# A change to a kernel

A Trainium2 kernel in Tile. Each change is traced through the code before it is run; then its result is given, and at the end why.

## The inputs

From the reference program:

~~~python
kernel_name = 'mk_gnn_preln_d1_gnn_r8_719f78'
~~~

The reference program's inputs, by name, type and shape:

~~~text
x: float32 [12500, 128]
src: int32 [212500]
dst: int32 [212500]
edge_attr_128: float32 [212500, 128]
edge_weight1: float32 [212500, 1]
L0_gnn_Wq: float32 [128, 128]
L0_gnn_bq: float32 [128]
L0_gnn_Wk: float32 [128, 128]
L0_gnn_bk: float32 [128]
L0_gnn_Wv: float32 [128, 128]
L0_gnn_bv: float32 [128]
L0_gnn_Wo: float32 [128, 128]
L0_gnn_bo: float32 [128]
L0_gnn_lam: float32 []
~~~

## The kernel

This version passes the check below. Parts that the changes do not touch are left out, as marked.

~~~python
from contextlib import ExitStack
import concourse.bass as bass
import concourse.tile as tile
from concourse import mybir
from concourse._compat import with_exitstack
F32 = mybir.dt.float32
BF = mybir.dt.bfloat16
I32 = mybir.dt.int32
AF = mybir.ActivationFunctionType
ALU = mybir.AluOpType
AX = mybir.AxisListType
PSUM = bass.MemoryType.PSUM
DRAM = bass.MemoryType.DRAM
HEADS = 8
# ... lines 15 to 20 left out
def general_path(ctx: ExitStack, tc: tile.TileContext, x, src, dst, edge_attr,
                              edge_weight, Wq, bq, Wk, bk, Wv, bv, Wo, bo, lam, out):
    nc = tc.nc
    N, F = x.shape
    E = src.shape[0]
    P = 128
    NH = -(-N // P)
# ... lines 28 to 32 left out
    B = 4
# ... lines 34 to 40 left out
    consts = ctx.enter_context(tc.tile_pool(name="consts", bufs=1))
# ... lines 42 to 52 left out
    nc.vector.tensor_scalar(ident_hi, ident, float(P), None, op0=ALU.mult)
    earlier = consts.tile([P, P], F32, name="earlier")
    nc.vector.tensor_scalar(earlier, jp, 0.0, None, op0=ALU.is_lt)
    later = consts.tile([P, P], F32, name="later")
    nc.vector.tensor_scalar(later, jp, 0.0, None, op0=ALU.is_gt)
    slots = consts.tile([P, P], BF, name="slots")
    nc.gpsimd.iota(slots, pattern=[[1, P]], base=0, channel_multiplier=0,
                   allow_small_or_imprecise_dtypes=True)
# ... lines 61 to 67 left out
    end = consts.tile([P, NH], F32, name="end")
# ... lines 69 to 105 left out
    with tc.tile_pool(name="prep", bufs=1) as prep:
# ... lines 107 to 120 left out
        nc.sync.dma_start(lam_sb, lam[None, :].to_broadcast([P, 1]))
        nc.gpsimd.tensor_tensor(att, weight, lam_sb.to_broadcast([P, J + 1]), op=ALU.pow)
# ... lines 123 to 135 left out
    with tc.tile_pool(name="node", bufs=2) as node, \
            tc.tile_pool(name="node_ps", bufs=2, space=PSUM) as node_ps, \
# ... lines 138 to 175 left out
        nc.tensor.matmul(before_ps, later, upto[:, NH - 1:NH], start=True, stop=True)
        before = hist.tile([P, 1], F32, name="before", bufs=1)
        nc.vector.tensor_copy(before, before_ps)
        nc.vector.tensor_scalar(end, upto, before, None, op0=ALU.add)
        nc.vector.tensor_sub(start, end, degree)
    def to_rows(pool, at, shape, name):
        p = shape[0]
        a = pool.tile([P] + shape[1:], I32, name=name + "_a")
        b = pool.tile([P] + shape[1:], I32, name=name + "_b")
        c = pool.tile([P] + shape[1:], I32, name=name + "_c")
# ... lines 186 to 192 left out
    with tc.tile_pool(name="work", bufs=3) as work, \
            tc.tile_pool(name="tables", bufs=3) as tables, \
            tc.tile_pool(name="edge_ps", bufs=1, space=PSUM) as edge_ps:
        whole = edge_attr[:J * P, :].rearrange("(p j) f -> p j f", p=P)
        table = start
        for j, nb, p in groups:
            ea = work.tile([P, B, F], F32, name="ea", bufs=4)
# ... lines 200 to 213 left out
            for b in range(nb):
# ... lines 215 to 217 left out
                nc.tensor.matmul(same_ps[:p, b, :p], lo_b[:p, j + b:j + b + 1].to_broadcast([p, p]),
                                 ident_b[:p, :p], start=True, stop=False)
                nc.tensor.matmul(same_ps[:p, b, :p], hi_b[:p, j + b:j + b + 1].to_broadcast([p, p]),
# ... lines 221 to 225 left out
            at = work.tile([P, 2, B], F32, name="at")
# ... lines 227 to 230 left out
                same = work.tile([P, P], F32, name="same", bufs=2)
# ... lines 232 to 243 left out
            eT_ps = edge_ps.tile([P, B, P], F32, name="eT_ps", bufs=2)
            for b in range(nb):
                nc.tensor.transpose(eT_ps[:, b, :p], ea[:p, b, :], ident[:p, :p])
            eT = work.tile([P, B, P], F32, name="eT", bufs=2)
            nc.scalar.copy(eT[:, :nb, :p], eT_ps[:, :nb, :p])
            k_ps = edge_ps.tile([P, B, F], F32, name="k_ps", bufs=2)
            nc.tensor.matmul(k_ps[:p, :nb, :], ones[:, :p], bk_row[:, :nb, :], start=True, stop=False)
            for b in range(nb):
                nc.tensor.matmul(k_ps[:p, b, :], eT[:, b, :p], wk, start=False, stop=(b == nb - 1))
            prod = work.tile([P, B, 3, F], F32, name="prod", bufs=2)
            nc.vector.tensor_mul(prod[:p, :nb, 0:2, :], qq[:p, :nb, :, :],
                                 k_ps[:p, :nb, None, :].to_broadcast([p, nb, 2, F]))
            nc.vector.tensor_mul(prod[:p, :nb, 2, :], qq[:p, :nb, 0, :], qq[:p, :nb, 1, :])
            line = work.tile([P, B, R], F32, name="line")
            nc.vector.tensor_reduce(line[:p, :nb, :LOG],
                                    prod[:p, :nb].rearrange("p b i (h d) -> p b (i h) d", d=DIM),
                                    AX.X, ALU.add)
            nc.scalar.copy(line[:p, :nb, ATT], att[:p, j:j + nb])
            nc.scalar.copy(line[:p, :nb, DST:],
                           dst_f[:p, j:j + nb, None].to_broadcast([p, nb, R - DST]))
# ... lines 264 to 274 left out
    with tc.tile_pool(name="scan", bufs=2) as scan, \
# ... lines 276 to 278 left out
        for s in range(NS):
            ls = scan.tile([P, 4, C, R], F32, name="ls", bufs=3)
            nc.sync.dma_start(ls.rearrange("p g c r -> p g (c r)"), lists[s])
            for c0 in range(0, C, NB):
# ... lines 283 to 285 left out
                for to, lo, n in ((logit, 0, R), (weight, ATT, 1), (node_id, DST, 1)):
                    nc.gpsimd.tensor_copy(
                        to.rearrange("p c (g r) -> p g c r", g=4),
                        ls[:, :, c0:c0 + NB, lo:lo + n].to_broadcast([P, 4, NB, R]))
# ... lines 290 to 338 left out
    with tc.tile_pool(name="ends", bufs=1) as ends, \
# ... lines 340 to 344 left out
        some = ends.tile([P, NH], F32, name="some")
        nc.vector.tensor_scalar(some, degree, 0.0, None, op0=ALU.is_gt)
        for g in range(4):
# ... lines 348 to 350 left out
            nc.vector.tensor_scalar(e_g, end, float((g + 1) * Q), None, op0=ALU.min)
# ... lines 352 to 356 left out
        for lo in range(0, NH, NFIN):
# ... lines 358 to 365 left out
            for g in range(4):
                m_g = st[:, :, g, 0:LOG]
                nc.vector.tensor_add(m_g, m_g,
                                     pen[:, g, part, None].to_broadcast([P, NFIN, LOG]))
# ... lines 370 to 391 left out
            nc.vector.tensor_mul(score, score,
                                 some[:, part, None].to_broadcast([P, NFIN, HEADS]))
            h = fin.tile([P, NFIN, F], F32, name="h")
            nc.vector.tensor_mul(h.rearrange("p n (h d) -> p (n h) d", d=DIM),
                                 v_sb[:, part, :].rearrange("p n (h d) -> p (n h) d", d=DIM),
                                 score.rearrange("p n h -> p (n h)")[:, :, None]
                                 .to_broadcast([P, NFIN * HEADS, DIM]))
# ... lines 399 to 420 left out
def ordered_path(ctx: ExitStack, tc: tile.TileContext, flag, x, src, dst, edge_attr, edge_weight,
                 Wq, bq, Wk, bk, Wv, bv, Wo, bo, lam, out):
    nc = tc.nc
    N, F = x.shape
    E = src.shape[0]
    P = 128
    NI = -(-N // P)
    NP = P * NI
    BE, JN = 512, 4
# ... lines 430 to 432 left out
    G = T - 1
# ... lines 434 to 436 left out
    EL = E - (NB - 1) * BE
# ... lines 438 to 454 left out
        of = parts_of(u)
# ... lines 456 to 478 left out
    def pin(inst):
        engine = str(inst.ins.engine)
        if engine in pinned:
            tc.add_manual_dep(inst.ins, pinned[engine], mybir.DependencyInfo(
                mybir.DependencyClass.NoSync, mybir.DependencyReason.DATA), reason="in order")
        pinned[engine] = inst.ins.name
        return inst
    consts = ctx.enter_context(tc.tile_pool(name="consts", bufs=1))
    jp = consts.tile([P, P], I32, name="jp")
    pin(nc.gpsimd.iota(jp, pattern=[[1, P]], base=0, channel_multiplier=-1))
    ident = consts.tile([P, P], F32, name="ident")
    pin(nc.vector.tensor_scalar(ident, jp, 0.0, None, op0=ALU.is_equal))
# ... lines 491 to 493 left out
    pin(nc.scalar.dma_start(bk_all, bk[None, :].to_broadcast([P, F])))
    pin(nc.scalar.dma_start(bq_all, bq[None, :].to_broadcast([P, F])))
# ... lines 496 to 502 left out
    pin(nc.gpsimd.iota(threes, pattern=[[3, W]], base=0, channel_multiplier=-1,
                   allow_small_or_imprecise_dtypes=True))
    nc.vector.tensor_scalar(threes, threes, 0.0, None, op0=ALU.is_le)
    nc.vector.tensor_reduce(third, threes, AX.X, ALU.add)
    before = consts.tile([P, 1], F32, name="before")
# ... lines 508 to 512 left out
    bv3, bo3 = [b3[:, i, None, :].to_broadcast([3, JN, F]) for i in (0, 2)]
    bk_lead = b3[:, 1, None, 0::DIM].to_broadcast([3, JN, HEADS])
# ... lines 515 to 540 left out
    end = S * G
    edges = ctx.enter_context(ExitStack())
    gath = edges.enter_context(tc.tile_pool(name="gath", bufs=QQ))
    load = edges.enter_context(tc.tile_pool(name="load", bufs=2))
    sources = {}
    def load_sources(t):
        if t < G:
            sources[t] = load.tile([P, S, JN], I32, name="sources", bufs=IDX)
            pin(nc.sync.dma_start(
                sources[t], src[:end * BE].rearrange("(s b p j) -> p s b j", s=S, b=G, p=P)[:, :, t, :]))
# ... lines 551 to 555 left out
    qqs, st, eas, behind, base_v = {}, {}, {}, {}, {}
# ... lines 557 to 559 left out
    def fetch(t):
        if t >= T:
            return
        at, part = block_rows(t)
        relb = None
        if t < G:
            relb = load.tile([K3, S, BE], BF, name="relb")
            pin(nc.sync.dma_start(relb, rel_d[part].rearrange("(s b) e -> s b e", b=G)
                                  [None, :, at, :].to_broadcast([K3, S, BE])))
        far = load.tile([R, BE + 1], BF, name="far", bufs=4)
        lo = t * BE
        of = bass.AP(far_d.tensor, far_d.offset + lo, [[G * BE, S], [0, H3], [1, BE + 1]])
# ... lines 572 to 580 left out
    def fetch_rows(t, of=range(S)):
# ... lines 582 to 588 left out
    def fetch_edges(g):
        if g < end:
            ea = eas[g] = load.tile([P, JN * F], F32, name="ea", bufs=EDGES)
            pin(nc.sync.dma_start(
                ea, edge_attr[:end * BE, :].rearrange("(s b p j) f -> p s b (j f)", s=S, b=G, p=P)
                [:, g % S, g // S, :]))
    ohs = {}
    def one_hots(g):
        if g < end:
# ... lines 598 to 602 left out
    def gather(g, held=None):
        if g < end:
            qq = qqs[g] = firsts[g] if g < FIRST else gath.tile([P, JN, F], F32, name="qq")
# ... lines 606 to 616 left out
    def raw_rectify(g):
        for j in range(JN):
            row = qqs[g][:, j, :]
# ... lines 620 to 622 left out
    def fetch_few():
        few["i"] = consts.tile([EL, 2], I32, name="few_i")
        for i, t in enumerate((src, dst)):
            pin(nc.sync.dma_start(few["i"][:, i:i + 1], t[end * BE:, None]))
    def gather_few():
        rows = gath.tile([P, JN, F], F32, name="qq")[:EL]
        few["q"], few["ea"] = rows[:, 0:2, :], rows[:, 2, :]
        pin(nc.sync.dma_start(few["ea"], edge_attr[end * BE:, :]))
# ... lines 631 to 656 left out
        pin(nc.scalar.activation(of, sq, AF.Sqrt, bias=eps, scale=1.0 / F))
# ... lines 658 to 661 left out
    with tc.tile_pool(name="prep", bufs=1) as prep, \
            tc.tile_pool(name="node", bufs=2) as node, \
            tc.tile_pool(name="prep_ps", bufs=2, space=PSUM) as prep_ps, \
            tc.tile_pool(name="node_ps", bufs=3, space=PSUM) as node_ps:
# ... lines 666 to 694 left out
        pin(nc.sync.dma_start(lam_sb, lam[None, :].to_broadcast([RW, 1])))
# ... lines 696 to 725 left out
        with tc.If(lam_v != 0x3F800000):
            nc.gpsimd.tensor_tensor(weight, weight, lam_sb.to_broadcast([RW, RC]), op=ALU.pow)
        def turn_edges(of, to, which=range(RB)):
# ... lines 729 to 738 left out
            return prep.tile([P, RC], BF, name="of", tag="of")[:RW]
        due = places.bitcast(F32)
        pin(nc.gpsimd.iota(due, pattern=[[RATE, T], [START, S]], base=0, channel_multiplier=0,
                           allow_small_or_imprecise_dtypes=True))
        def near_due():
            offset = prep.tile([1, T, S], F32, name="offset", tag="terms")
# ... lines 745 to 775 left out
        def bring_to_size():
            small = room[:, 3 * F:3 * F + 8 * HEADS].rearrange("p (i h) -> p i h", h=HEADS)
            top, low, size, square, side, lead, half, scale = [small[:, i] for i in range(8)]
# ... lines 779 to 784 left out
            pin(nc.vector.tensor_mul(heads_of(v), heads_of(bk_all),
                                     top[:, :, None].to_broadcast([P, HEADS, DIM])))
# ... lines 787 to 789 left out
            mirror.update(v=v, w=w, size=size, length=low, side=side, lead=lead, half=half, sums=small[:, 4:6])
        def reflect():
# ... lines 792 to 802 left out
            v_both = v[:, None, :].to_broadcast([P, 2, F])
# ... lines 804 to 806 left out
            pin(nc.vector.tensor_mul(along.rearrange("p (i h) -> p i h", i=2), along.rearrange("p (i h) -> p i h", i=2),
                                     half[:, None, :].to_broadcast([P, 2, HEADS])))
            for i in range(2):
                pin(nc.vector.tensor_mul(heads_of(w[:, i]), heads_of(v),
                                         along[:, i * HEADS:(i + 1) * HEADS, None].to_broadcast([P, HEADS, DIM])))
# ... lines 812 to 845 left out
        def nodes_q(p):
            n, g = len(tiles_of(p)), order[p]
            q_ps = node_ps.tile([P, JN, F], F32, name="q_ps")
            for b in range(n):
                pin(nc.tensor.matmul(q_ps[:, b, :], hTs[p][:, b, :], wq, start=(b == 0),
                                     stop=(b == n - 1)))
            q = xq[:, g * JN:g * JN + n, :]
            pin(nc.vector.tensor_add(q, q_ps[:, :n], bq_all[:, None, :].to_broadcast([P, n, F])))
            pin(nc.sync.dma_start(units(q_table, g * 2, n // 2, F),
                                  q.rearrange("p (u k) f -> p u (k f)", k=2)))
            del hTs[p]
# ... lines 857 to 875 left out
        def raw_measure(lo, hi, g):
            if g == lo:
                now["stats"] = node.tile([P, 4 * JN, 6], F32, name="raw_stats", bufs=1)
            for j in range(JN):
                pin(nc.vector.bn_stats(now["stats"][:, (g - lo) * JN + j, :], qqs[g][:, j, :]))
# ... lines 881 to 888 left out
        def raw_turn(g):
            h_ps = node_ps.tile([P, JN, P], F32, name="h_ps")
            for j in range(JN):
                pin(nc.tensor.transpose(h_ps[:, j, :], qqs[g][:, j, :], ident))
            hT = raw["hT"][g] = node.tile([P, JN, P], F32, name="hT", bufs=2)
            pin(nc.scalar.copy(hT, h_ps))
        def raw_product(g):
            q_ps = raw["q"][g] = node_ps.tile([P, JN, F], F32, name="q_ps")
            for j in range(JN):
                pin(nc.tensor.matmul(q_ps[:, j, :], raw["hT"][g][:, j, :], wq, start=(j == 0),
                                     stop=(j == JN - 1)))
        def raw_add(g):
            pin(nc.vector.tensor_add(qqs[g], raw["q"].pop(g), bq_all[:, None, :].to_broadcast([P, JN, F])))
# ... lines 902 to 907 left out
        def beside(turn, *of):
            side.setdefault(turn, []).append(of)
# ... lines 910 to 920 left out
        for lo, turn in ((0, 7), (4, 11), (8, 15), (12, 20)):
            for g in range(lo, lo + 4):
                beside(turn + g - lo, raw_measure, lo, lo + 4, g)
            beside(turn + 4, raw_root)
            beside(turn + 5, raw_invert)
# ... lines 926 to 930 left out
        def aside(turn):
            for of in side.pop(turn, []):
# ... lines 933 to 943 left out
                    now["tiles"] = node.tile([P, 20, 6], F32, name="stats", bufs=1)
                pin(nc.vector.bn_stats(now["tiles"][:, at - lo, :], row_of(at)))
                if at == hi - 1:
                    measured.append(sum_up(node, now["tiles"][:, :hi - lo], hi - lo, inv[:, lo:hi], shift[:, lo:hi]))
# ... lines 948 to 957 left out
        for g in range(-2, GN):
# ... lines 959 to 971 left out
            for of in range(RAW):
                turn = (5 * of - 30) // 4
                if max(turn, -2) == g:
# ... lines 975 to 981 left out
        for turn in range(GN, GN + 2):
            aside(turn)
# ... lines 984 to 1002 left out
    class Nodes:
# ... lines 1004 to 1012 left out
            self.ab = fin.tile([P, JN, 2, 2 * H3], F32, name="ab", bufs=3) if to is None else to
            for i, u in enumerate(self.of):
                both = slice(2 * i, 2 * i + 2)
                pin(nc.sync.dma_start(self.ab[:, both].rearrange("p k i c -> p k (i c)"),
                                      sums[parts_of(u)[0]][u * UN:(u + 1) * UN].rearrange(
                                          "(p k) i c -> p k (i c)", p=P)))
        def load_last(self, to, q, which):
            of = [u for u in self.of if len(parts_of(u)) > which]
            if of:
                s, i = parts_of(of[0])[which], self.of.index(of[0])
                assert all(parts_of(u)[which] == s for u in of) and of == self.of[i:i + len(of)]
                pin(q.dma_start(
                    to[:, 2 * i:2 * (i + len(of))].rearrange("p (u k) i c -> p u (k i c)", k=2),
                    sums[s][of[0] * UN:(of[0] + len(of)) * UN].rearrange(
                        "(u p k) i c -> p u (k i c)", p=P, k=2)))
        def normalize(self, lo, hi):
            if lo == 0 and self.h is None:
                self.h = fin.tile([P, JN, F], F32, name="h", bufs=4)
            for b in range(lo, min(hi, self.n)):
                n = column(2 * self.of[b // 2] + b % 2)
                pin(nc.scalar.activation(self.h[:, b, :], self.x[:, b, :], AF.Relu,
                                         bias=shift[:, n:n + 1], scale=inv[:, n:n + 1]))
        def scores(self):
            n = self.n
            score = self.score = fin.tile([P, JN, HEADS], F32, name="score")
            halves_of(self.ab[:, :n], nc.vector)
            scores_of(self.ab[:, :n], score[:, :n])
        def turn(self, to):
            for b in range(self.n):
                pin(nc.tensor.transpose(to[:, b, :], self.h[:, b, :], ident))
            if self.hT is None:
                self.hT = fin.tile([P, JN, P], F32, name="hT")
            pin(nc.scalar.copy(self.hT[:, :self.n], to[:, :self.n]))
        def product(self, to, bias, w):
            pin(nc.tensor.matmul(to[:, :self.n, :], ones3, bias[:, :self.n, :], start=True, stop=False))
            for b in range(self.n):
                pin(nc.tensor.matmul(to[:, b, :], self.hT[:, b, :], w, start=False,
                                     stop=(b == self.n - 1)))
        def project_v(self, to):
            self.held = to
            self.product(to, bv3, wv)
        def keep_v(self, to):
            self.product(to, bv3, wv)
            self.held = self.h[:, :self.n]
            pin(nc.scalar.copy(self.held, to[:, :self.n]))
        def weigh(self, to):
            pin(nc.vector.tensor_mul(
                self.h[:, :self.n, :].rearrange("p n (h d) -> p (n h) d", d=DIM),
                to[:, :self.n, :].rearrange("p n (h d) -> p (n h) d", d=DIM),
                self.score[:, :self.n, :].rearrange("p n h -> p (n h)")[:, :, None]
                .to_broadcast([P, self.n * HEADS, DIM])))
        def project_o(self, to):
            n = self.n
            self.product(to, bo3, wo)
            o = self.h[:, :n]
            self.held = to
            pin(nc.scalar.activation(o, to[:, :n], AF.Copy, scale=SLOPE))
        def add_x(self, engine):
            n, to = self.n, self.held
            o, y = self.h[:, :n], self.x[:, :n]
            pin(nc.vector.tensor_max(to[:, :n], o, to[:, :n]))
            pin(engine.tensor_add(y, to[:, :n], y))
        def store(self):
            for i, u in enumerate(self.of):
                y = self.x[:, 2 * i:2 * i + 2, :].rearrange("p k f -> p (k f)")
                if u < NU - 1:
                    pin(nc.sync.dma_start(units(out, u, 1, F)[:, 0, :], y))
                else:
                    pin(nc.sync.dma_start(out[u * UN:, :].rearrange("(p k) f -> p (k f)", k=2),
                                          y[:LAST, :]))
    pairs, todo = {}, sorted((stored_at(u), u) for u in range(NU) if stored_at(u) is not None)
    for t in range(0, T - 1, 2):
        if len(todo) > 1 and todo[1][0] <= t:
            pairs[t] = Nodes([todo.pop(0)[1], todo.pop(0)[1]])
    rest, left = [], sorted([u for _, u in todo] + [u for u in range(NU) if stored_at(u) is None])
    while left:
        n = 2 if len(left) > 1 and left[1] == left[0] + 1 else 1
        rest.append(Nodes(left[:n]))
        left = left[n:]
    rest.sort(key=lambda of: -of.n)
    with tc.tile_pool(name="work", bufs=2) as work, \
            tc.tile_pool(name="scan", bufs=2) as scan, \
# ... lines 1095 to 1101 stand in the diff
            pin(nc.scalar.copy(eT, eT_ps))
            eTs[g] = eT
        def project(g):
            qks[g] = ps.tile([P, 2, JN, F], F32, name="qk_ps", bufs=2)
            k_ps = qks[g][:, 0]
            for j in range(JN):
                pin(nc.tensor.matmul(k_ps[:, j, :], eTs[g][:, j, :], wk, start=(j == 0), stop=False))
            pin(nc.tensor.matmul(k_ps.rearrange("p j (h d) -> p j h d", d=DIM)[:, :, :, 0], ones3, bk_lead,
                                 start=False, stop=True))
            del eTs[g]
        def spread_q(g):
            s, d = g % S, st[g // S]
            qd_ps = qks[g][:, 1]
            for j in range(JN):
                pin(nc.tensor.matmul(qd_ps[:, j, :], ohs[g][:, j * P:(j + 1) * P],
                                     d["win"][:, s, :], start=(j == 0), stop=(j == JN - 1)))
            qds[g] = work.tile([P, JN, F], F32, name="qd")
            pin(nc.scalar.copy(qds[g], qd_ps))
            del ohs[g]
        def logits(g):
            s, t = g % S, g // S
            if s == 0:
                lTs[t] = scan.tile([P, JN, S, H3], F32, name="lT", bufs=4)
            prod = work.tile([P, JN, 3, F], F32, name="prod", bufs=1)
            pin(nc.vector.tensor_mul(prod[:, :, 0:2, :].rearrange("p j i f -> p i j f"),
                                     qqs[g][:, None].to_broadcast([P, 2, JN, F]), qks[g]))
            pin(nc.vector.tensor_mul(prod[:, :, 2, :], qds[g], qks[g][:, 0]))
            pin(nc.vector.tensor_reduce(lTs[t][:, :, s, :],
                                        prod.rearrange("p j i (h d) -> p j (i h) d", d=DIM), AX.X,
                                        ALU.add))
            del qks[g], qds[g], qqs[g]
        last = {}
        assert len(rest) <= REST
        for i in range(2):
# ... lines 1136 to 1142 stand in the diff
            l_ps = small([R, P, JN], "l_ps")
            for j in range(JN):
                pin(nc.tensor.transpose(l_ps[:, :, j], lTs[t][:, j].rearrange("p s c -> p (s c)"),
                                        ident))
            st[t]["l"] = l_ps.rearrange("r p j -> r (p j)")
        def turn_head(t):
            n = HEAD // JN
            h_ps = small([R, n, JN], "h_ps")
            for j in range(JN):
                pin(nc.tensor.transpose(h_ps[:, :, j], lTs[t][:n, j].rearrange("p s c -> p (s c)"),
                                        ident[:n, :n]))
            st[t]["l_head"] = h_ps.rearrange("r p j -> r (p j)")
            if t == 0:
                l_few = scan.tile([R, HEAD], F32, name="l_few", bufs=1)
                pin(nc.scalar.copy(l_few, st[t]["l_head"]))
                pin(nc.sync.dma_start(l_end[:R - H3, :], l_few[H3:, :]))
        def logits_few():
            eT_ps = small([P, EL], "few_ps")
            pin(nc.tensor.transpose(eT_ps, few["ea"], ident[:EL, :EL]))
            eT = scan.tile([P, EL], F32, name="few_eT", bufs=1)
            pin(nc.scalar.copy(eT, eT_ps))
            k_ps = small([EL, F], "few_ps")
            pin(nc.tensor.matmul(k_ps, ones3[:, :EL], b3[:, 1, :], start=True, stop=False))
            pin(nc.tensor.matmul(k_ps, eT, wk, start=False, stop=True))
            prod = work.tile([P, JN, 3, F], F32, name="prod", bufs=1)[:EL, 0]
            for i in range(2):
                pin(nc.vector.tensor_mul(prod[:, 2 * i, :], few["q"][:, i, :], k_ps))
            pin(nc.vector.tensor_mul(prod[:, 1, :], few["q"][:, 0, :], few["q"][:, 1, :]))
            l = scan.tile([EL, H3], F32, name="few_l", bufs=1)
            pin(nc.vector.tensor_reduce(l, prod.rearrange("p i (h d) -> p (i h) d", d=DIM), AX.X,
                                        ALU.add))
            l_ps = small([H3, EL], "few_ps")
            pin(nc.tensor.transpose(l_ps, l, ident[:EL, :EL]))
            lT = scan.tile([H3, EL], F32, name="few_lT", bufs=1)
            pin(nc.scalar.copy(lT, l_ps))
            pin(nc.sync.dma_start(l_end[R - H3:, :EL], lT))
        def scan_here(t):
            d = st[t]
            u = d["u"] = d["l"]
            pin(nc.vector.tensor_tensor_scan(u, d["far"][:, :BE], u, last.get("u", -FAR), op0=ALU.add,
                                             op1=ALU.max))
            last["u"] = scan.tile([R, 1], F32, name="carry")
            pin(nc.vector.tensor_copy(last["u"], u[:, BE - 1:]))
        def scan_head(t):
            far = st[t]["far"]
            u = scan.tile([R, HEAD], F32, name="u_head")
            pin(nc.vector.tensor_tensor_scan(u, far[:, :HEAD], st[t]["l_head"], last["u"], op0=ALU.add,
                                             op1=ALU.max))
            head = st[t - 1]["head"] = scan.tile([R, HEAD], F32, name="head")
            pin(nc.vector.tensor_tensor_scan(head[:, ::-1], far[:, HEAD:0:-1], u[:, ::-1], -FAR,
                                             op0=ALU.add, op1=ALU.max))
        def scan_on(t):
            d = st[t]
            n = BE if t < G else HEAD
            u = gath.tile([P, JN, F], F32, name="qq")[:R].rearrange("r j f -> r (j f)")
            d["u"] = u
            pin(nc.vector.tensor_tensor_scan(u[:, :n], d["far"][:, :n], d["l"] if t < G else l_end,
                                             last.get("u", -FAR), op0=ALU.add, op1=ALU.max))
            last["u"] = u[:, BE - 1:]
            if t > G - 2:
                head = st[t - 1]["head"] = scan.tile([R, HEAD], F32, name="head")
                pin(nc.vector.tensor_tensor_scan(head[:, ::-1], d["far"][:, HEAD:0:-1],
                                                 u[:, HEAD - 1::-1], -FAR, op0=ALU.add, op1=ALU.max))
        def scan_back(t):
            d = st[t]
            if t < G:
                m = d["m"] = scan.tile([R, BE], F32, name="m")
                pin(nc.vector.tensor_tensor_scan(m[:, ::-1], d["far"][:, BE:0:-1], d["u"][:, ::-1],
                                                 d["head"][:, 0:1], op0=ALU.add, op1=ALU.max))
            else:
                head = st[t - 1]["head"]
                m = d["m"] = scan.tile([R, HEAD], F32, name="m_end", bufs=1)
                pin(nc.vector.tensor_sub(m, head, l_end))
        def turn_max(t):
            d = st[t]
            n, width = (P, BE) if t < G else (HEAD // JN, HEAD)
            m_ps = d["mT"] = small([P, JN, R], "m_ps")
            for j in range(JN):
                pin(nc.tensor.transpose(m_ps[:n, j, :], d["m"][:, j:width:JN], ident[:R, :R]))
        def powers(t):
            d = st[t]
            mT = d["mT"].rearrange("p j (s c) -> p j s c", s=S)
            if t < G:
# ... lines 1226 to 1228 left out
                pin(nc.vector.tensor_sub(e, lTs[t], mT))
                pin(nc.scalar.activation(e, e, AF.Exp, scale=SCALE))
                d["weigh"] = [(back, 0, JN)]
                del lTs[t]
# ... lines 1233 to 1241 left out
        def weigh_powers(t):
            at, part = block_rows(t)
            n = P if t < G else HEAD // JN
            for back, lo, hi in st[t]["weigh"]:
                att = att_t[:, part, lo:hi].rearrange("p (s b) j -> p j s b", b=G)[:, :, :, at:at + 1]
                pin(nc.vector.tensor_mul(back[:n, :, :, 1, :], back[:n, :, :, 0, :],
                                         att[:n].to_broadcast([n, hi - lo, S, H3])))
        def select(t):
# ... lines 1250 to 1253 left out
        def show_ends(t):
            sel = st[t]["sel"] = work.tile([P, JN, S, W], F32, name="sel", bufs=3)
            for i in range(0, JN, 2):
                d = small([P, 2, S, W], "d_ps")
# ... lines 1258 to 1262 left out
        def to_rows(t):
# ... lines 1264 to 1266 left out
            if t < G - 2:
                w_ps = small([3 * W, S, 2 * H3], "w_ps")
# ... lines 1269 to 1278 left out
            w_ps = small([W, S, 2 * H3], "w_ps")
# ... lines 1280 to 1286 left out
        def put_rows(t, of=range(S), q=nc.sync):
# ... lines 1288 to 1293 left out
            if S - 1 in of:
                del st[t], base_v[t]
        def later(f, t, *more):
            if 0 <= t < T:
                f(t, *more)
        def nodes_before(t, s):
            new, old = pairs.get(t - t % 2), pairs.get(t - t % 2 - 2)
            if new and t % 2 == 1 and s == 4:
                new.project_v(small([P, JN, F], "node_ps"))
            if t == G - 1 and s == 4:
                new.keep_v(small([P, JN, F], "node_ps"))
            if old and t % 2 == 0 and s == 4:
                old.project_o(small([P, JN, F], "node_ps"))
        def nodes_between(t, s):
# ... lines 1308 to 1313 left out
            if new and even and s == 3:
# ... lines 1315 to 1317 left out
                else:
                    new.turn(small([P, JN, P], "node_ps"))
            if new and not even and s == 0:
                new.scores()
            if new and not even and s == 1:
                new.turn(small([P, JN, P], "node_ps"))
            if new and not even and s == 4:
                new.weigh(new.held)
            if old and even and s == (1 if t < T else 2):
                old.turn(small([P, JN, P], "node_ps"))
# ... lines 1328 to 1336 left out
        def begin_rest(at):
            if at in turned:
                late.update(zip(turned[at], halves(len(turned[at]))))
            for r, (of, begin) in enumerate(zip(rest, starts)):
# ... lines 1341 to 1345 left out
                if at == begin + 3:
                    of.hT = late[r]
                    of.turn(small([P, JN, P], "node_ps"))
                if at == begin + 4:
                    of.keep_v(small([P, JN, F], "node_ps"))
# ... lines 1351 to 1364 left out
        def first_term(g):
            of = parts_q[g]
            n = of.shape[1]
# ... lines 1368 to 1370 left out
        def other_terms(g):
            of, q3 = parts_q[g]
            n = of.shape[1]
            rest = small([P, JN, F], "rest_ps")[:, :n]
# ... lines 1375 to 1381 left out
        def put_terms(g):
            of, q3, rest = parts_q.pop(g)
            n = of.shape[1]
# ... lines 1385 to 1397 left out
            elif t % 2 == 1 and s == 2:
                other_terms(g)
            elif t % 2 == 1 and s == 3:
                third_term(g)
            elif t % 2 == 1 and s == 4:
                put_terms(g)
        raw_hT, raw_q = {}, {}
        def raw_last(g):
            k, lo = g % 6, 16 + g // 6 * 4
            if not 0 <= g or lo >= RAW:
                return
            if k == 0:
                now["stats"] = scan.tile([P, 4 * JN, 6], F32, name="raw_stats", bufs=1)
            if k < 4:
                for j in range(JN):
                    pin(nc.vector.bn_stats(now["stats"][:, k * JN + j, :], qqs[lo + k][:, j, :]))
            elif k == 4:
                of, by = [raw[i][:, lo:lo + 4, :].rearrange("p g j -> p (g j)") for i in ("inv", "shift")]
                now["root"] = root_of(*sum_up(scan, now["stats"], 4 * JN, of, by, bufs=1))
            else:
                invert(*now.pop("root"))
        def raw_turn(g):
            if SOON <= g < RAW:
                h_ps = small([P, JN, P], "node_ps")
                for j in range(JN):
                    pin(nc.tensor.transpose(h_ps[:, j, :], qqs[g][:, j, :], ident))
                raw_hT[g] = fin.tile([P, JN, P], F32, name="hT")
                pin(nc.scalar.copy(raw_hT[g], h_ps))
        def raw_product(g):
            if SOON <= g < RAW:
                q_ps = raw_q[g] = small([P, JN, F], "node_ps")
                for j in range(JN):
                    pin(nc.tensor.matmul(q_ps[:, j, :], raw_hT[g][:, j, :], wq, start=(j == 0),
                                         stop=(j == JN - 1)))
                del raw_hT[g]
        def raw_add(g):
            if SOON <= g < RAW:
                pin(nc.vector.tensor_add(qqs[g], raw_q.pop(g),
                                         bq_all[:, None, :].to_broadcast([P, JN, F])))
        def show_places():
            pin(nc.gpsimd.iota(show_of[0], pattern=[[1, JN], [JN, S], [0, W]], base=1,
                               channel_multiplier=-1, allow_small_or_imprecise_dtypes=True))
            pin(nc.gpsimd.iota(show_of[1][0:1], pattern=[[0, JN], [0, S], [1, W]], base=1,
                               channel_multiplier=0, allow_small_or_imprecise_dtypes=True))
        def show():
            pin(nc.vector.tensor_scalar(shows, show_of[0], 0.0, -1.0, op0=ALU.is_equal, op1=ALU.mult))
            pin(nc.vector.tensor_copy(shows[0:1], show_of[1][0:1]))
        top_f, head_f = tops.bitcast(F32), heads.bitcast(F32)
        def flat(of):
            return of.rearrange("o t s -> o (t s)")
        def sorted_in():
            bad_ps = small([1, P], "bad_ps")
            pin(nc.tensor.transpose(bad_ps[:, :RW], bad, ident[:RW, :RW]))
            pin(nc.vector.tensor_reduce(found[:, 0:1], bad_ps[:, :RW], AX.X, ALU.max))
        def least(i, of):
            return lambda: pin(nc.vector.tensor_reduce(found[:, i:i + 1], of, AX.X, ALU.min))
        def most(i, of):
            return lambda: pin(nc.vector.tensor_reduce(found[:, i:i + 1], of, AX.X, ALU.max))
        def test(of, bound, op):
            return lambda: pin(nc.vector.tensor_scalar(of, of, bound, None, op0=op))
        def minus(to, a, b):
            return lambda: pin(nc.vector.tensor_sub(to, a, b))
        def as_f(to, of):
            return lambda: pin(nc.vector.tensor_copy(to, of))
        def one(i):
            return found[:, i:i + 1]
        tests = [
            sorted_in, test(one(0), 0.0, ALU.is_gt), as_f(base_f, bases), as_f(top_f, tops),
            as_f(head_f, heads), minus(head_f[:, 1:], head_f[:, 1:], top_f[:, :T - 1]),
            least(6, flat(head_f[:, 1:])), test(one(6), 0.5, ALU.is_lt),
            minus(top_f, top_f, base_f), most(1, flat(top_f)), test(one(1), float(W) - 0.5, ALU.is_gt),
            lambda: pin(nc.vector.tensor_tensor(halo[:, 1:S], base_f[:, 0, 1:S], base_f[:, 1, 1:S],
                                                op=ALU.is_equal)),
            most(2, halo[:, 1:S]),
            minus(halo[:, 0:S - 2], base_f[:, 1, 2:S], base_f[:, 0, 1:S - 1]),
            test(halo[:, 0:S - 2], float(W) - 0.5, ALU.is_lt), most(3, halo[:, 0:S - 2]),
            test(one(4), -float(NEAR), ALU.is_lt), test(one(5), float(NEAR), ALU.is_gt), most(7, found[:, 0:7]), as_f(flag, one(7))]
        products = str(mybir.EngineType.PE)
        fetch_rows(1, [0, 1])
        turn(0)
        project(0)
        spread_q(0)
        turn(1)
        turn(2)
        raw_rectify(SOON)
        for g in range(end):
            s, t = g % S, g // S
            nodes_before(t, s)
            if g >= FIRST:
                gather(g + LOOK)
# ... lines 1488 to 1499 stand in the diff
                later(turn_head, t - 1)
                later(scan_here, t - 2)
                if t > 1:
                    scan_head(t - 1)
                later(select, t - 2)
            elif s == 1:
                later(scan_back, t - 2)
                if t == 1:
                    logits_few()
            elif s == 2:
                later(turn_max, t - 2)
                later(powers, t - 2)
                if t == G - 1:
                    turn_logits(t - 1)
                    scan_on(t - 1)
            elif s == 3:
                later(show_ends, t - 2)
                later(weigh_powers, t - 2)
                fetch(t + 2)
            else:
                later(to_rows, t - 2)
                if t < G - 1:
                    later(turn_logits, t - 1)
            ahead, k = (t + 2, s - 3) if s > 2 else (t + 1, s + 2)
            fetch_rows(ahead, [k])
            later(put_rows, t - 2 if s == 4 else t - 3, [(s + 1) % S])
            if t == G - 1:
                if s < 3:
                    select(G - 2 + s)
                if s == 2:
                    show_ends(G - 2)
                elif s == 4:
                    show_ends(G - 1)
            behind[g + 1, 2] = pinned[products]
            raw_last(g - 3)
            raw_add(g + SOON - 2)
            raw_product(g + SOON - 1)
            raw_turn(g + SOON)
            if SOON <= g + SOON + 1 < RAW:
                raw_rectify(g + SOON + 1)
            nodes_between(t, s)
            terms_between(t, s)
            if g == 4:
                show_places()
            elif g == 7:
                show()
            elif 0 <= g - 21 < len(tests):
                tests[g - 21]()
            begin_rest(g - (end - DRAIN))
            if g < S:
                of = [u for u in range(NU) if g in parts_of(u)]
                pin(nc.scalar.dma_start(
                    sums[g][of[0] * UN:(of[0] + len(of)) * UN].rearrange(
                        "(n p) i c -> p n (i c)", p=P),
                    blank[:, None, :].to_broadcast([P, 2 * len(of), 2 * 2 * H3])))
        leaving, last_pair = pairs[G - 3], pairs[G - 1]
        turn_logits(G - 1)
        show_ends(G)
        leaving.store()
        put_rows(G - 3, range(1, S))
        scan_on(G - 1)
        scan_back(G - 2)
        turn_max(G - 2)
        scan_on(G)
        scan_back(G - 1)
        powers(G - 2)
        turn_max(G - 1)
        scan_back(G)
        turn_max(G)
        powers(G - 1)
        weigh_powers(G - 2)
        powers(G)
        to_rows(G - 2)
        put_rows(G - 2)
        weigh_powers(G - 1)
        to_rows(G - 1)
        put_rows(G - 1)
        weigh_powers(G)
        to_rows(G)
        put_rows(G, q=nc.scalar)
        for which, q in ((0, nc.sync), (1, nc.scalar)):
            for r, of in enumerate(rest):
                of.load_last(ends_ab[:, r * JN:r * JN + of.n] if which == 0 else of.more, q, which)
        last_pair.scores()
        last_pair.weigh(last_pair.held)
        last_pair.turn(small([P, JN, P], "node_ps"))
        last_pair.project_o(small([P, JN, F], "node_ps"))
        last_pair.add_x(nc.vector)
        last_pair.store()
        score = scan.tile([P, len(rest) * JN, HEADS], F32, name="end_score", bufs=1)
        for r, of in enumerate(rest):
            ab, engine = ends_ab[:, r * JN:r * JN + of.n], nc.vector if r == 0 else nc.gpsimd
# ... lines 1592 to 1598 stand in the diff
        for r in range(len(rest) + 2):
            if r < len(rest):
                of = rest[r]
                of.score = score[:, r * JN:(r + 1) * JN]
                scores_of(ends_ab[:, r * JN:r * JN + of.n], of.score[:, :of.n])
                of.weigh(of.held)
                of.turn(small([P, JN, P], "node_ps"))
                of.project_o(places_o[r])
            if 0 <= r - 2:
                rest[r - 2].add_x(nc.vector)
                rest[r - 2].store()
@with_exitstack
def kernel_body(ctx: ExitStack, tc: tile.TileContext, x, src, dst, edge_attr,
                              edge_weight, Wq, bq, Wk, bk, Wv, bv, Wo, bo, lam, out):
    nc = tc.nc
    given = (x, src, dst, edge_attr, edge_weight, Wq, bq, Wk, bk, Wv, bv, Wo, bo, lam, out)
    flags = ctx.enter_context(tc.tile_pool(name="flags", bufs=1))
    flag = flags.tile([1, 1], I32, name="flag")
    ordered_path(tc, flag, *given)
    other = nc.values_load(flag[0:1, 0:1], min_val=0, max_val=1)
    with tc.If(other != 0):
        general_path(tc, *given)
_INS = ['x', 'src', 'dst', 'edge_attr_128', 'edge_weight1', 'L0_gnn_Wq', 'L0_gnn_bq', 'L0_gnn_Wk',
        'L0_gnn_bk', 'L0_gnn_Wv', 'L0_gnn_bv', 'L0_gnn_Wo', 'L0_gnn_bo', 'L0_gnn_lam']
_OUTS = [((12500, 128), 'float32')]
def kernel(**inputs):
    import numpy as _np
    import concourse.bacc as _bacc
    import concourse.tile as _tile
    from concourse import mybir as _mybir
    from concourse.bass_utils import run_bass_kernel_spmd as _run
    nc = _bacc.Bacc("TRN2", target_bir_lowering=False, num_devices=1)
    arrays, args = {}, []
    for name in _INS:
        a = _np.ascontiguousarray(inputs[name])
        arrays[f"in_{name}_dram"] = a
        args.append(nc.dram_tensor(f"in_{name}_dram", a.shape, _mybir.dt.from_np(a.dtype), kind="ExternalInput").ap())
    for i, (shape, dtype) in enumerate(_OUTS):
        dt = _mybir.dt.from_np(_np.dtype(dtype))
        args.append(nc.dram_tensor(f"out_{i}_dram", shape, dt, kind="ExternalOutput").ap())
    with _tile.TileContext(nc) as tc:
        kernel_body(tc, *args)
    r = _run(nc, [arrays], core_ids=[0])
    got = tuple(r.results[0][f"out_{i}_dram"] for i in range(len(_OUTS)))
    return got[0]
~~~

## The check

Each version is built for the chip and then run in the instruction-level simulator with its race detector on. The run must end, and the outputs must be finite and agree with the reference within bounds. A version can fail by a data race, a semaphore race, a deadlock, NaN or inf, wrong values, a read of memory that it has not written, or a refusal by the build. The simulator fills memory that was never written with NaN and refuses most reads of bytes that still belong to an earlier tile. Tile gives a tile its slot at its first write; tiles of one tag take their slots in the order in which the code first writes them, while other ready work may be reordered; a deadlock over slots is found when the kernel is built. The race detector takes semaphore waits and drains, with what follows from them, as order. Queue order serves between TensorE's matmuls and transposes, except in the row-tile case below; on another engine it does not order a compute instruction's write after an earlier compute instruction's read, whatever the distance. It also counts as data races, when nothing orders them, two engines on one PSUM bank and 32-partition quadrant, reads included; two matmuls from different row tiles of one tiling mode into one bank and quadrant; and two Pool instructions in which different Q7 cores both read or both write the same 16 partitions, the cores being counted from each operand's start partition. A wait on an engine's compute instruction covers its earlier compute instructions. Most reads of SBUF or PSUM bytes last written under another tensor's name are refused, padding included.

## Change 1, to the kernel above

~~~diff
--- before.py
+++ after.py
@@ -1095,7 +1095,7 @@
             tc.tile_pool(name="ps", bufs=1, space=PSUM) as ps:
         qks, eTs, qds, lTs = {}, {}, {}, {}
         def turn(g):
-            eT_ps = ps.tile([P, JN, P], F32, name="eT_ps", bufs=1)
+            eT_ps = ps.tile([P, JN, P], F32, name="eT_ps", bufs=2)
             for j in range(JN):
                 pin(nc.tensor.transpose(eT_ps[:, j, :], eas[g][:, j * F:(j + 1) * F], ident))
             eT = work.tile([P, JN, P], F32, name="eT", bufs=3)
@@ -1136,7 +1136,7 @@
             ends_t.append(scan.tile([K4, P], BF, name=f"ends_t{i + 2}", bufs=1))
             nc.vector.memset(ends_t[-1][0:1, :], 1.0)
         def small(shape, name):
-            return ps.tile(shape, F32, name=name, tag="small", bufs=3)
+            return ps.tile(shape, F32, name=name, tag="small", bufs=2)
         l_end = scan.tile([R, HEAD], F32, name="l_end", bufs=1)
         nc.vector.memset(l_end, 0.0)
         def turn_logits(t):
@@ -1488,12 +1488,12 @@
             fetch_edges(g + EDGES)
             if s == 1:
                 load_sources(t + IDX)
+            if g + 3 < end:
+                turn(g + 3)
             if g + 1 < end:
                 project(g + 1)
                 behind[g + 1, 0] = pinned[products]
                 spread_q(g + 1)
-            if g + 3 < end:
-                turn(g + 3)
             logits(g)
             one_hots(g + 3)
             if s == 0:
@@ -1592,7 +1592,7 @@
             if of.more is not None:
                 pin(engine.tensor_add(ab, ab, of.more))
             halves_of(ab, engine)
-        places_o = [ps.tile([P, JN, F], F32, name="eT_ps", bufs=1)]
+        places_o = [ps.tile([P, JN, F], F32, name="eT_ps", bufs=2)]
         for r in range(2):
             qk_ps = ps.tile([P, 2, JN, F], F32, name="qk_ps", bufs=2)
             places_o += [qk_ps[:, 0], qk_ps[:, 1]]
~~~

### Trace

1. The diff, hunk by hunk.
- Hunk 1: tag `eT_ps` in PSUM pool `ps`, bufs 1 to 2.
- Hunk 2: tag `small` in `ps`, bufs 3 to 2.
- Hunk 3: `turn(g + 3)` moves before `project(g + 1)` and `spread_q(g + 1)`; it touches `eT_ps`, `eT` (bufs=3), `eTs` and the pinned order on TensorE and ScalarE.
- Hunk 4: `places_o[0]`, tag `eT_ps`, bufs 1 to 2.

2. PSUM space. The Trainium skill, page "PSUM — Partial Sum Buffer", gives 8 banks of 2048 bytes per partition. `eT_ps` is 4×128×4 = 2048 bytes, one bank. `qk_ps` is 2×4×128×4 = 4096 bytes, two slots, four banks. `small` holds `[P, JN, F]`, one bank per slot. Before: 2048 + 8192 + 6144 = 16384. After: 4096 + 8192 + 4096 = 16384. The total fits exactly, and both `eT_ps` calls agree on bufs=2.

3. Hunk 3: are three `eT` slots enough? The prologue runs `turn(0)`, `project(0)`, `turn(1)`, `turn(2)`: eT0 is read, eT1 and eT2 are live. At g = 0, `turn(3)` now writes eT3 before `project(1)`; live are 1, 2, 3, and eT3 takes eT0's slot, freed by `project(0)`. At g = 1, eT4 needs eT1's slot, freed by `project(1)` in trip 0. At a middle g, eT(g+3) needs only `project(g)`, issued one trip earlier. From g = end−3 no turn is issued. Three live tiles meet `bufs=3`, so no cycle forms here.

4. The moved read of `eas[g + 3]`: its writer is the `dma_start` in `fetch_edges`, which still stands above the moved lines. `behind[g + 1, 0] = pinned[products]` still follows `project(g + 1)` directly and names its last matmul. On ScalarE the `eT` copy now precedes the `qds` copy and waits only on its transposes and `project(g)`, both earlier.

5. Hunk 2: which `small` tiles outlive their call? With S = 5 steps (s = 0 to 4), `turn_logits(t - 1)` at s = 4 writes `l_ps` and stores `st[t]["l"]`. Its readers come in the next round: `later(scan_here, t - 2)` at s = 0 sets `u = d["u"] = d["l"]` and scans in place, and `scan_back(t - 2)` at s = 1 reads `d["u"][:, ::-1]`. So `l_ps` holds one slot from s = 4 until s = 1. One slot remains for everything in that window.

6. The window by hand, first occurrence: t = 1, s = 4 writes `l_ps(0)` (slot A). At t = 2, s = 0, `turn_head(1)` writes `h_ps` (slot B), read by `scan_head(1)` in the same step. Then `raw_product` and `raw_turn` take `small` tiles while their g is below RAW.

7. Does the raw chain hold a slot across steps? `raw_product(g + SOON - 1)` writes `q_ps = raw_q[g] = small(...)`; its reader `raw_add(g + SOON - 2)` runs in the following trip. Between them `raw_turn(g + SOON)` takes another `small`, and the next trip's `turn_head` another. At g = 9 (t = 1, s = 4) the order is `w_ps` skipped (t−2 < 0), `l_ps(0)`, `q_ps`, `h_ps` of `raw_turn`. `l_ps(0)` is freed by `scan_back(0)` at g = 11. `q_ps` is freed by `raw_add` at g = 10, pinned on VectorE after `logits(10)`. The third tile's transposes wait on TensorE for one of these, and `project(11)` is pinned behind them. `raw_add` at g = 10 is also pinned after `scan_head(1)`, which reads `turn_head(1)`, pinned on TensorE behind the blocked transposes. `scan_back(0)` is later still on VectorE. That is a cycle, if 9 + SOON < RAW; SOON and RAW are left out.

8. A case free of those constants: a pair at odd t. At s = 4 `nodes_before` runs `new.project_v(small(...))`, which sets `self.held = to` (slot A). Its reader is `new.weigh(new.held)` in `nodes_between`, at the end of the trip. Between them `to_rows(t - 2)` takes `w_ps` (B) and `turn_logits(t - 1)` takes `l_ps`, which can wait for B; the reader of `w_ps` is left out. After `weigh`, A is free. At the next s = 0 `h_ps` takes A and is released. This closes.

9. Even t, s = 4: `old.project_o(small(...))` is held until `add_x`, whose call in lines 1328 to 1336 is left out. `l_ps` then fills the second slot. If `add_x` follows the next s = 0 `scan_head`, `turn_head` has no slot and the cycle of step 7 repeats.

10. The epilogue: `turn_max(G - 1)` writes `m_ps`, `turn_max(G)` a second, and `powers(G - 1)` frees the first before `to_rows(G - 2)`. `turn_max(G - 2)` is read by `powers(G - 2)` before either. Two slots suffice on the printed lines.

11. Weighing. Space, hunk 3 and hunk 4 close. Tile adds the waits at slot reuse with fewer slots or more, so no race arises from the slot counts. The printed lines show two long-lived `small` tiles, `l_ps` and `q_ps`, and a third request pinned ahead of both releases. `raw_last` shows RAW reaching beyond 16 (`lo = 16 + g // 6 * 4`), so the raw chain runs into the loop, and its overlap with `l_ps` is likely though not certain. The forecast is a deadlock over `small` slots, found at build.

Verdict before the run: it deadlocks (chance of passing: 17 in 100).

### Result

The version deadlocked.

~~~text
DeadlockException: Deadlock detected!
Tile node_ps_2302 (needed by I-2303, InstMatmult from kernel.py::1423) is waiting for a slot of tag 'small' of pool 'ps' (bufs=2); all of that tag's slots are held by l_ps_2285, node_ps_2297.
Tile ea_2544 (needed by I-2545, InstDMACopy from kernel.py::592) is waiting for a slot of tag 'ea' (without tag= or offset=, a tile's tag is its name) of pool 'load' (bufs=6); all of that tag's slots are held by ea_2108, ea_2179, ea_2257, ea_2327, ea_2406, ea_2473.
If the tiles on a line above must be live at the same time, raise bufs= for their tag or give some of them another tag.
  line 1639, in kernel: with _tile.TileContext(nc) as tc:
~~~

## Trying a fix

Step 7 found it. The waiting `node_ps_2302` is the tile of `raw_turn`; the holders are `l_ps_2285` and, likely, `q_ps` of `raw_product` as `node_ps_2297`. The `ea_2544` line likely follows from the stall. A repair must restore a third `small` place within eight banks.

~~~diff
--- before.py
+++ after.py
@@ -1096,5 +1096,5 @@
         qks, eTs, qds, lTs = {}, {}, {}, {}
         def turn(g):
-            eT_ps = ps.tile([P, JN, P], F32, name="eT_ps", bufs=2)
+            eT_ps = ps.tile([P, JN, P], F32, name="eT_ps", tag="small", bufs=4)
             for j in range(JN):
                 pin(nc.tensor.transpose(eT_ps[:, j, :], eas[g][:, j * F:(j + 1) * F], ident))
@@ -1137,5 +1137,5 @@
             nc.vector.memset(ends_t[-1][0:1, :], 1.0)
         def small(shape, name):
-            return ps.tile(shape, F32, name=name, tag="small", bufs=2)
+            return ps.tile(shape, F32, name=name, tag="small", bufs=4)
         l_end = scan.tile([R, HEAD], F32, name="l_end", bufs=1)
         nc.vector.memset(l_end, 0.0)
@@ -1593,5 +1593,5 @@
                 pin(engine.tensor_add(ab, ab, of.more))
             halves_of(ab, engine)
-        places_o = [ps.tile([P, JN, F], F32, name="eT_ps", bufs=2)]
+        places_o = [ps.tile([P, JN, F], F32, name="eT_ps", tag="small", bufs=4)]
         for r in range(2):
             qk_ps = ps.tile([P, 2, JN, F], F32, name="qk_ps", bufs=2)
~~~

One tag of four banks plus four for `qk_ps` is again 16384 bytes. The passing kernel needed at most three `small` tiles and one `eT_ps` at once in code order, so four shared slots cover both, and two `eT_ps` tiles still fit when a slot is free. The early `turn(g + 3)` adds one short-lived tile. The risk is the new common order of first writes, or a fault in left-out lines; both look small. Chance of passing: 88 in 100.

The patched version passed the check.

The build, the race detector and the value check pass with one tag of four slots; it was not run on a chip. The patch cures the fault but gives up reserved slots: beside three live `small` tiles, one `eT_ps` fits. "A repair must restore" is too strong: moving the raw chain's tiles was untried. "adds one short-lived tile" is false: the hunk only moves `turn(g + 3)`. Hunk 3 alone stays unproven.

## Why change 1 failed

The check, the message and `pin` give the rule: a tile takes a free slot at its first write, and pinned instructions keep code order on their engine, so a slot must be freed by something that does not stand behind that write. Before the change a third `small` slot took `h_ps`, and `nc.scalar.copy(raw_hT[g], h_ps)` freed it for `turn_head`. The numbers fit `q_ps` as `node_ps_2297`: 2298 to 2301 are left for the four matmuls of `raw_product` before `node_ps_2302`.

On a chip. The build stops while the instructions are being ordered, so no program exists and nothing reaches a chip.

The trace in hindsight. The forecast was right. Step 7 decided it, and it holds. It rested on SOON and RAW, which are left out, and step 11 inferred the overlap from `lo = 16 + g // 6 * 4`. That line does not show that RAW exceeds 16, as step 11 says, because `raw_last` returns when `lo >= RAW`. The result settles that the raw chain overlaps a live `l_ps`.

Steps 8, 9 and 10 were not tested at two slots, since the build stopped earlier. The second cycle suspected in step 9 stays open there. The patched version shares four slots between `small` and `eT_ps` and does not stall.

To carry over. When `bufs` of a shared tag is lowered in a kernel that pins engine order, list the tiles of that tag whose last reader comes after the first write of another tile of the tag, in the same loop trip or a later one. At each new tile, check that a slot is freed by an instruction that does not itself wait behind that tile's first write.
